# A change to a kernel

A Trainium2 kernel in Tile. Each change is traced through the code before it is run; then its result is given, and at the end why.

## The inputs

From the reference program:

~~~python
kernel_name = 'mk_adj_preln_d4_adj_128_3893f7'
~~~

The reference program's inputs, by name, type and shape:

~~~text
x: float32 [2708, 128]
adj: float32 [2708, 2708]
L1_gnn_msg_w: float32 [128, 256]
L1_gnn_msg_b: float32 [128]
L1_gnn_upd_w: float32 [128, 256]
L1_gnn_upd_b: float32 [128]
L1_gnn_ln_w: float32 [128]
L1_gnn_ln_b: float32 [128]
L2_gnn_W_msg: float32 [128, 128]
L2_gnn_b_msg: float32 [128]
L2_gnn_W_ih: float32 [384, 128]
L2_gnn_W_hh: float32 [384, 128]
L2_gnn_b_ih: float32 [384]
L2_gnn_b_hh: float32 [384]
L3_gnn_ff0_w: float32 [2, 128, 128]
L3_gnn_ff1_w: float32 [2, 128, 128]
L3_gnn_attn_w: float32 [2, 256]
L3_gnn_g1: float32 [128]
L3_gnn_b1: float32 [128]
L3_gnn_g2: float32 [128]
L3_gnn_b2: float32 [128]
~~~

## The kernel

This version passes the check below. Parts that the changes do not touch are left out, as marked.

~~~python
from contextlib import ExitStack
import concourse.bass as bass
import concourse.tile as tile
from concourse import mybir
from concourse._compat import with_exitstack
from concourse.masks import make_identity
F32 = mybir.dt.float32
BF16 = mybir.dt.bfloat16
AF = mybir.ActivationFunctionType
ALU = mybir.AluOpType
AX = mybir.AxisListType
U16 = mybir.dt.uint16
I32 = mybir.dt.int32
U8 = mybir.dt.uint8
PSUM = bass.MemoryType.PSUM
P = 128
N = 2708
D = 128
NT = (N + P - 1) // P
FULL = N // P
TAIL = N - FULL * P
CH = 512
CHUNKS = [(c, min(CH, N - c)) for c in range(0, N, CH)]
# ... lines 24 to 28 left out
NB = (N + JB - 1) // JB
S = 8
E = P
GROUPS = [(t, min(4, NT - t)) for t in range(0, NT, 4)]
# ... lines 33 to 38 left out
def listed_layers(ctx: ExitStack, tc: tile.TileContext, x, adj, w, out, flag):
    nc = tc.nc
    const = ctx.enter_context(tc.tile_pool(name="const", bufs=1))
    small = ctx.enter_context(tc.tile_pool(name="small", bufs=3))
    dram = ctx.enter_context(tc.tile_pool(name="dram", bufs=1, space=bass.MemoryType.DRAM))
    wdram = ctx.enter_context(tc.tile_pool(name="wdram", bufs=2, space=bass.MemoryType.DRAM))
    ps = ctx.enter_context(tc.tile_pool(name="ps", bufs=2, space=PSUM))
    def bank(name):
        return ps.tile([P, CH], F32, tag="ps", name=name)
    xs = const.tile([P, NT, D], F32, name="xs")
    h = const.tile([P, NT, D], F32, name="hs")
    adjT = dram.tile([P, NT, N], F32, name="adjT")
    nc.vector.memset(xs[:, NT - 1, :], 0.0)
    nc.sync.dma_start(xs[:, 0:4, :], x[0 : 4 * P, :].rearrange("(t p) d -> p t d", p=P))
    def load_rest():
        for t, k in GROUPS[1:-1]:
# ... lines 55 to 57 left out
    ident = const.tile([P, P], F32, name="ident")
    make_identity(nc, ident)
# ... lines 60 to 63 left out
    def load_columns(pool, name):
        k = w[name].shape[0] // P
        t = pool.tile([P, k], F32, name=name)
        nc.sync.dma_start(t, w[name].rearrange("(k p) -> p k", p=P), allow_slow_non_contiguous=True)
        return t
    def load_rows(pool, name):
        t = pool.tile([P, w[name].shape[0]], F32, name=name)
        nc.sync.dma_start(t, w[name].partition_broadcast(P))
        return t
# ... lines 73 to 93 left out
    def scale_rows(dst, src, rstd, shift, func):
        for q in range(len(src)):
            nc.scalar.activation(dst[q], src[q], func, bias=shift[:, q : q + 1], scale=rstd[:, q : q + 1])
# ... lines 97 to 101 left out
    def span(t, k):
        return t * P, min(k * P, N - t * P)
    def turn(dst, p, rows, k, first=0, copy=None):
        for q in range(k):
            m = size(first + q)
            nc.tensor.transpose(p[:, q * P : q * P + m], rows(q)[0:m, :], ident[0:m, 0:m])
        n = span(first, k)[1]
        (copy or nc.vector.tensor_copy)(dst, p[:, 0:n])
# ... lines 110 to 112 left out
    keep = lists.enter_context(tc.tile_pool(name="keep", bufs=1))
    val = keep.tile([P, NT, NB, S], F32, name="val")
    col = keep.tile([P, NT, NB, S], U16, name="col")
    own = keep.tile([P, NT], F32, name="own")
# ... lines 117 to 127 left out
    nc.gpsimd.tensor_copy(ident_h, ident)
    part = keep.tile([P, 1], F32, name="part")
    nc.gpsimd.iota(part, [[0, 1]], base=0, channel_multiplier=1, allow_small_or_imprecise_dtypes=True)
    before = keep.tile([P, P], BF16, name="before")
# ... lines 132 to 139 left out
    for q in range(2):
        nc.gpsimd.tensor_copy(xb[q][:, :, 4 * S : 4 * S + R], part.unsqueeze(1).to_broadcast([P, NB, R]))
# ... lines 142 to 147 left out
    hT = sumT
    with tc.tile_pool(name="l0c", bufs=1) as fix:
        offdiag = fix.tile([P, P], F32, name="offdiag")
        nc.vector.tensor_scalar(offdiag, ident, -1.0, 1.0, ALU.mult, ALU.add)
        sums = fix.tile([P, NT, len(GROUPS)], F32, name="sums")
        nc.gpsimd.memset(sums, 1.0)
        RT = NT - 4
        flat = fix.tile([P, 4, RT], F32, name="flat")
        shifts, ve, rstd, tmp = (flat[:, q, :] for q in range(4))
# ... lines 157 to 161 left out
        def sum_squares(pool):
            for t in range(4, NT):
                junk = pool.tile([P, D], F32, name="junk")
                nc.scalar.activation(
                    junk, xs[:, t, :], AF.Square, bias=shifts[:, t - 4 : t - 3], accum_out=ve[:, t - 4 : t - 3]
# ... lines 167 to 174 left out
        def normal_rows(g):
            t, k = GROUPS[g]
            scale_rows(tiles_of(h, t, k), tiles_of(xs, t, k), rstd[:, t - 4 :], shifts[:, t - 4 :], AF.Relu)
        with (
            tc.tile_pool(name="l0", bufs=2) as rows,
            tc.tile_pool(name="l0k", bufs=2) as pool,
            tc.tile_pool(name="l0t", bufs=8) as turned,
            tc.tile_pool(name="l0p", bufs=1, space=PSUM) as acc,
        ):
            accs = [acc.tile([P, CH], F32, name=f"acc{c}") for c in range(len(CHUNKS))]
# ... lines 185 to 192 left out
            def list_row_tile(n):
# ... lines 194 to 205 left out
                nc.gpsimd.tensor_tensor(marks[n][:, 0:m], a[:, d0 : d0 + m], ident[:, 0:m], ALU.mult)
# ... lines 207 to 219 left out
            def sign_sums(n):
# ... lines 221 to 223 left out
                dg = marks.pop(n)[:, 0:m]
                nc.scalar.activation(dg, dg, AF.Copy, accum_out=own[:, n : n + 1])
# ... lines 226 to 232 left out
            def turn_blocks(gi, j):
                g0, gk = GROUPS[gi]
                i0, iw = span(g0, gk)
                k = size(j)
                p = bank("p_T")
                for q in range(gk):
                    m = size(g0 + q)
                    nc.tensor.transpose(
                        p[0:k, q * P : q * P + m], sets[gi][0:m, q, j * P : j * P + k], ident[0:m, 0:m]
                    )
                aT = turned.tile([P, CH], F32, name="aT")
                nc.scalar.activation(aT[0:k, 0:iw], p[0:k, 0:iw], AF.Copy, accum_out=sums[0:k, j, gi : gi + 1])
                nc.sync.dma_start(adjT[0:k, j, i0 : i0 + iw], aT[0:k, 0:iw])
            with tc.manual_schedule():
# ... lines 247 to 250 left out
                for gi, (g0, gk) in enumerate(GROUPS):
# ... lines 252 to 262 left out
                    for j in range(NT):
                        turn_blocks(gi, j)
                        now = len(steps) * (j + 1) // NT if gk == 4 else min(len(steps), j + 1)
                        for step in steps[done:now]:
                            if not ahead:
                                aggregate_rows(*step)
                        done = now
# ... lines 270 to 276 left out
                        if j == NT - 2 and gi + 1 < len(GROUPS):
# ... lines 278 to 281 left out
                for ci, (c, cw) in enumerate(CHUNKS):
                    copy = nc.vector.tensor_copy if ci % 2 == 0 else nc.scalar.copy
                    copy(sumT[:, c : c + cw], accs[ci][:, 0:cw])
        deg = fix.tile([P, 3, NT], F32, name="deg")
        dsum, lim, fin = (deg[:, q, :] for q in range(3))
        nc.vector.reduce_sum(dsum, sums, AX.X)
        nc.vector.reciprocal(inv, dsum)
        nc.vector.tensor_scalar(lim, inv, FMAX, -FMAX, ALU.min, ALU.max)
        nc.vector.tensor_tensor(fin, lim, inv, ALU.is_equal)
        nc.vector.tensor_tensor(inv, lim, fin, ALU.mult)
    W_msgT, W_ihT, W_hhT = load(late, "W_msgT"), load(late, "W_ihT"), load(late, "W_hhT")
    b_msg, b_ih, b_hh = load_columns(late, "b_msg"), load_columns(late, "b_ih"), load_columns(late, "b_hh")
    ff0T, ff0, ff1T = load(late, "ff0T"), load(late, "ff0"), load(late, "ff1T")
    attn = load_columns(late, "attn")
    gain1, shift1, gain2, shift2 = (load_columns(late, v) for v in ("g1", "b1", "g2", "b2"))
    gate_b = late.tile([P, 2], F32, name="gate_b")
    half_b = late.tile([P, 1], F32, name="half_b")
    NX = 2 * D + 4
    w_x = late.tile([P, NX], F32, name="w_x")
    def late_weights():
        nc.vector.tensor_tensor(gate_b, b_ih[:, 0:2], b_hh[:, 0:2], ALU.add)
        nc.vector.tensor_scalar(gate_b, gate_b, 0.5, None, ALU.mult)
        nc.vector.tensor_scalar(half_b, b_hh[:, 2:3], 0.5, None, ALU.mult)
        nc.vector.tensor_copy(w_x[:, 0 : 2 * D], ff0T)
        for k in range(2):
            p = bank("p_w")[:, 0:2]
            nc.tensor.matmul(p, ff0[:, k, :], attn[:, 2 * k : 2 * k + 2], start=True, stop=True)
            nc.vector.tensor_copy(w_x[:, 2 * D + k : 2 * D + k + 1], p[:, 1:2])
            nc.vector.tensor_copy(w_x[:, 2 * D + 2 + k : 2 * D + 3 + k], p[:, 0:1])
    with (
        tc.tile_pool(name="l1c", bufs=1) as fix,
        tc.tile_pool(name="l1i", bufs=2) as work,
        tc.tile_pool(name="l1w", bufs=1) as once,
        tc.tile_pool(name="l1s", bufs=4) as selpool,
        tc.tile_pool(name="l1b", bufs=3) as three,
        tc.tile_pool(name="l1q", bufs=2) as putpool,
        tc.tile_pool(name="l1y", bufs=2, space=PSUM) as ypool,
        tc.tile_pool(name="l1m", bufs=2, space=PSUM) as mpool,
        tc.tile_pool(name="l1p", bufs=1, space=PSUM) as acc,
        tc.tile_pool(name="l1r", bufs=1, space=PSUM) as rpool,
# ... lines 322 to 331 stand in the diff
            nc.vector.tensor_tensor(rest, src, dst[0], ALU.subtract)
            nc.scalar.copy(dst[1], rest)
            nc.gpsimd.tensor_tensor(dst[2], rest, dst[1], ALU.subtract)
        state = {}
        def count_rows(t):
            some = work.tile([P, NB, S], BF16, name="some")
            nc.vector.tensor_scalar(some, val[:, t, :, :], 0.0, None, ALU.is_gt)
            with nc.allow_low_precision("counts up to 8"):
                nc.vector.reduce_sum(rows_n[:, t, :], some, AX.X)
        def compare(dst, numbers, op):
            nc.vector.tensor_tensor(
                dst.rearrange("p b (x r) -> p b x r", r=R),
                count_h.rearrange("p (x r) -> p x r", r=R).unsqueeze(1).to_broadcast([P, NB, P // R, R]),
                numbers.unsqueeze(2).to_broadcast([P, NB, P // R, R]),
                op,
            )
        def load_late(t):
            units = late_blocks[(t - 1) * AT_ONCE : t * AT_ONCE] if t > 0 else []
            if not units:
                return
            cols = work.tile([P, AT_ONCE, JB], F32, name="cols_a")
            state["late", t] = []
            for i, (n, b) in enumerate(units):
                m, k = size(n), width(b)
                nc.sync.dma_start(cols[0:m, i, 0:k], adj[n * P : n * P + m, b * JB : b * JB + k])
                state["late", t].append((n, b, cols[0:m, i, 0:k]))
        def list_late(t):
            units = state.pop(("late", t), [])
            for n, b, a in units:
                nc.vector.max(val[0 : size(n), n, b, :], a)
            for n, b, a in units:
                nc.vector.max_index(col[0 : size(n), n, b, :], val[0 : size(n), n, b, :], a)
        def rank(t):
            p = rpool.tile([P, CH], F32, tag="r", name="p_r")
            nc.tensor.matmul(p[:, 0:NB], before, rows_n[:, t, :], start=True, stop=True)
            nc.vector.tensor_copy(ends[:, t, :], p[:, 0:NB])
            nc.vector.tensor_copy(ends4, p[:, 0:NB].unsqueeze(2).to_broadcast([P, NB, R]))
        def describe(t):
            x = xb[t % 2]
            rest = once.tile([P, NB, S], F32, name="v_r")
            split([x[:, :, q * S : (q + 1) * S] for q in range(3)], val[:, t, :, :], rest)
# ... lines 373 to 383 left out
        def fetch(t, half):
# ... lines 385 to 391 left out
            nc.scalar.copy(
# ... lines 393 to 395 left out
        def place(t):
            st = state[t]
            lead = st["lead"]
            slot = work.tile([P, NB], F32, name="slot")
            nc.vector.tensor_scalar(slot, lead[:, :, R], part, -1.0, ALU.subtract, ALU.mult)
            hot = once.tile([P, NB, S], F32, name="hot")
            nc.vector.tensor_tensor(
                hot,
                count[:, 0:S].unsqueeze(1).to_broadcast([P, NB, S]),
                slot.unsqueeze(2).to_broadcast([P, NB, S]),
                ALU.is_equal,
            )
            picked = once.tile([P, NB, 4, S], F32, name="picked")
            for half, y in enumerate(st.pop("ys")):
                bs = slice(half * HB, (half + 1) * HB)
                nc.vector.tensor_tensor(
                    picked[:, bs, :, :],
                    y[:, :, 0 : 4 * S].rearrange("p b (q s) -> p b q s", s=S),
                    hot[:, bs, :].unsqueeze(2).to_broadcast([P, HB, 4, S]),
# ... lines 415 to 417 left out
            where = work.tile([P, NB], BF16, name="where")
            with nc.allow_low_precision("column numbers"):
                nc.vector.tensor_reduce(where, picked[:, :, 3, :], AX.X, ALU.max)
            nc.vector.reduce_sum(value, picked[:, :, 0:3, :], AX.XY)
            mine = work.tile([P, NB, P], BF16, name="mine")
            compare(mine, lead[:, :, 0:R], ALU.is_equal)
            st["value"], st["where"], st["mine"] = value, where, mine
        def put_values(t):
            st = state[t]
            for q, n in enumerate((HP, NB - HP)):
                st["put", q] = putpool.tile([P, n, P], F32, name=f"put{q}")
            for b in range(HP):
                nc.gpsimd.tensor_scalar(
                    st["put", 0][:, b, :], st["mine"][:, b, :], st["value"][:, b : b + 1], None, ALU.mult
                )
        def put_more(t, k):
            st = state[t]
            for b in range(HP + (NB - HP) * (k - 1) // (GB - 1), HP + (NB - HP) * k // (GB - 1)):
                nc.scalar.activation(
                    st["put", 1][:, b - HP, :], st["mine"][:, b, :], AF.Identity, scale=st["value"][:, b : b + 1]
                )
        def pass_on(t):
            st = state[t]
            p = rpool.tile([P, 2 * CH], BF16, tag="r", name="p_w")
            nc.tensor.transpose(p[0:NB, 0:E], st.pop("where"), ident_h)
            turned = work.tile([NB, E], BF16, name="where_T")
            nc.scalar.copy(turned, p[0:NB, 0:E])
            passed = wdram.tile([NB, E], BF16, name="passed")
            nc.sync.dma_start(passed, turned)
            st["spread"] = once.tile([P, NB, E], BF16, name="spread")
            nc.sync.dma_start(
                st["spread"].rearrange("p b e -> p (b e)"), passed.rearrange("b e -> (b e)").partition_broadcast(P)
            )
        def columns(t):
            st = state[t]
# ... lines 453 to 491 stand in the diff
            for b in range(b0, b0 + n):
                kb = width(b)
                for q in range(3):
                    nc.tensor.matmul(
                        p[:, b - b0, :], st["sel"][:, b, :], s3[:, q, t % 2, :], start=(q == 0), stop=False
                    )
                for q in range(3):
                    nc.tensor.matmul(
                        p[:, b - b0, :], st["cols"][0:kb, b, :], d3[0:kb, b, q, :], start=False, stop=(q == 2)
                    )
            st["p", k] = p
        def activate(t, k):
            n = min(4, NB - 4 * k)
            g = three.tile([P, 4, D], F32, name="g1")
            nc.scalar.activation(g[:, 0:n, :], state[t].pop(("p", k))[:, 0:n, :], AF.Gelu)
            state[t]["g", k] = g
        def gather(t, k):
            st = state[t]
            m = size(t)
            if k == 0 and t % 4 == 0:
                aggs[t // 4] = acc.tile([P, 4, P], F32, name="agg1")
            agg = aggs[t // 4][:, t % 4, 0:m]
# ... lines 514 to 526 stand in the diff
                aggs[g] = once.tile([D, 4, P], F32, name="aggT")
                if m < P:
                    nc.scalar.copy(aggs[g][:, 0 : k - 1, :], p[:, 0 : k - 1, :])
# ... lines 530 to 535 stand in the diff
            t, k = GROUPS[g]
            if step == 0:
                u = work.tile([P, 4, D], F32, name="u1")
                p = rpool.tile([P, CH], F32, tag="r", name="p_u")
                agg = aggs.pop(g)
                if size(t + k - 1) < P:
                    nc.vector.memset(u[:, k - 1, :], 0.0)
                for q in range(k):
                    m, c = size(t + q), (t + q) * P
                    pq = p[0:m, q * D : (q + 1) * D]
                    nc.tensor.matmul(pq, hT[:, c : c + m], upd_wT[:, 0, :], start=True, stop=False)
                    nc.tensor.matmul(pq, agg[:, q, 0:m], upd_wT[:, 1, :], start=False, stop=True)
                pv = p.rearrange("p (t d) -> p t d", t=4)
                bv = upd_b.unsqueeze(1).to_broadcast([P, 4, D])
                whole = k if size(t + k - 1) == P else k - 1
                nc.vector.tensor_tensor(u[:, 0:whole, :], pv[:, 0:whole, :], bv[:, 0:whole, :], ALU.add)
                if whole < k:
                    nc.vector.tensor_tensor(u[0:TAIL, whole, :], pv[0:TAIL, whole, :], upd_b[0:TAIL, :], ALU.add)
                ups[g] = [u]
            u = ups[g][0]
            rows = tiles_of(u, 0, k)
            if step == 1:
                nc.scalar.activation(u[:, 0:k, :], u[:, 0:k, :], AF.Gelu)
            if step == 2:
                nc.vector.tensor_tensor(u[:, 0:k, :], u[:, 0:k, :], h[:, t : t + k, :], ALU.add)
                ups[g].append(moments(rows, "n1u"))
            if step in (3, 6):
                ups[g].append(factors(*ups[g].pop()))
            if step == 4:
                scale_rows(rows, rows, *ups[g].pop(), AF.Identity)
                for v, op in ((ln_w, ALU.mult), (ln_b, ALU.add)):
                    nc.gpsimd.tensor_tensor(u[:, 0:k, :], u[:, 0:k, :], v.unsqueeze(1).to_broadcast([P, k, D]), op)
            if step == 5:
                nc.vector.tensor_tensor(xs[:, t : t + k, :], xs[:, t : t + k, :], u[:, 0:k, :], ALU.add)
                ups[g].append(moments(tiles_of(xs, t, k), "n2"))
            if step == 7:
                scale_rows(tiles_of(h, t, k), tiles_of(xs, t, k), *ups[g].pop(), AF.Relu)
                ups.pop(g)
        def updates(t):
            for g, (first, k) in enumerate(GROUPS):
                step = t - (first + k + 1)
                if 0 <= step < STEPS:
                    update(g, step)
        GB = (NB + 3) // 4
        def period(t, between=()):
            now, c, b, a = (0 <= t + q < NT for q in range(4))
            last = 0 <= t - 1 < NT
            if c and not between:
                put_values(t + 1)
            for k in range(GB):
                for step in between[k : k + 1]:
                    step()
                if now:
                    combine(t, k)
                    activate(t, k)
                if k < 2:
                    if last:
                        gather(t - 1, GB - 2 + k)
                    if k == 0 and c:
                        pass_on(t + 1)
                    if k == 1 and a:
                        rank(t + 3)
                    if k == 1 and last:
                        close_tile(t - 1)
                elif now:
                    gather(t, k - 2)
                if k in (1, 2) and b:
# ... lines 603 to 608 stand in the diff
                    if a:
                        select_rows(t + 3)
                    if now and t + 4 < NT:
                        count_rows(t + 4)
                    updates(t)
                if k > 0 and c:
                    put_more(t + 1, k)
                if k == 3 and c:
                    columns(t + 1)
                if k == 3 and b:
                    place(t + 2)
                if k == 4 and a:
                    finish_rows(t + 3)
                if k == 4:
                    load_late(t + 1)
                if k == GB - 1:
                    list_late(t)
        def spread_sums(g):
            t, k = GROUPS[g]
            p = mpool.tile([P, 4, D], F32, name="p_m")
            for q in range(k):
                m = size(t + q)
                nc.tensor.transpose(p[0:m, q, :], sumT[:, (t + q) * P : (t + q) * P + m], ident)
            state["p", g] = p
        def enter(g):
            t, k = GROUPS[g]
            p = state.pop(("p", g))
            for q in range(k):
                m = size(t + q)
                nc.vector.scalar_tensor_tensor(
                    xs[0:m, t + q, :], p[0:m, q, :], inv[0:m, t + q : t + q + 1], xs[0:m, t + q, :],
                    op0=ALU.mult, op1=ALU.add,
                )
            state["m", g] = moments(tiles_of(xs, t, k), "n1")
        def rows(g):
            t, k = GROUPS[g]
            scale_rows(tiles_of(h, t, k), tiles_of(xs, t, k), *factors(*state.pop(("m", g))), AF.Relu)
        def turn_rows(g):
            t, k = GROUPS[g]
            c, n = span(t, k)
            turn(hT[:, c : c + n], bank("p_h1"), lambda q: h[:, t + q, :], k, t, nc.scalar.copy)
        def blocks_of(g):
            return 4 * g, min(4, NB - 4 * g)
        def destinations(g):
            b0, bn = blocks_of(g)
            p = bank("p_d")
            pv = p.rearrange("p (b d) -> p b d", b=4)
            for b in range(b0, b0 + bn):
                k = width(b)
                nc.tensor.matmul(pv[0:k, b - b0, :], hT[:, b * JB : b * JB + k], msg_wT[:, 1, :], start=True, stop=True)
            whole = bn if width(b0 + bn - 1) == JB else bn - 1
            state["d", g] = [
                (pv[0:k, q0:q1, :], [d3[0:k, b0 + q0 : b0 + q1, q, :] for q in range(3)], q0, q1, k)
                for q0, q1, k in ((0, whole, JB), (whole, bn, width(NB - 1)))
                if q1 > q0
            ]
# ... lines 665 to 671 stand in the diff
                nc.scalar.copy(dst[1], r)
                nc.gpsimd.tensor_tensor(dst[2], r, dst[1], ALU.subtract)
        def fetch_both(t):
            for half in range(2):
                fetch(t, half)
        def put_rest(t):
            for k in range(1, GB):
                put_more(t, k)
        with tc.manual_schedule():
            for step, n in (
                (spread_sums, 0), (spread_sums, 1), (rank, 0), (enter, 0),
                (select_rows, 0), (describe, 0), (enter, 1), (spread_sums, 2), (rows, 0), (turn_rows, 0),
# ... lines 684 to 690 stand in the diff
                (split_destinations, 3), (put_values, 0), (destinations, 4), (put_rest, 0), (finish_rows, 2),
            ):
                step(n)
            def fourth():
                split_destinations(4)
                destinations(5)
            def fifth():
                split_destinations(5)
                put_values(1)
            period(0, (fourth, fifth))
            for t in range(1, NT + 1):
                period(t)
            for t in range(NT + 1, NT + 1 + STEPS):
                updates(t)
        lost = fix.tile([P, 3, NT], F32, name="lost1")
        nc.vector.reduce_sum(lost[:, 0, :], rows_n, AX.X)
        nc.vector.tensor_scalar(lost[:, 1, :], own, 0.0, None, ALU.is_gt)
        nc.vector.tensor_scalar(lost[:, 2, :], own, 0.0, None, ALU.is_lt)
        nc.vector.tensor_tensor(lost[:, 0, :], lost[:, 0, :], lost[:, 1, :], ALU.add)
        nc.vector.tensor_tensor(lost[:, 0, :], lost[:, 0, :], lost[:, 2, :], ALU.subtract)
        nc.vector.tensor_tensor(lost[:, 0, :], lost[:, 0, :], total, ALU.not_equal)
        nc.vector.reduce_sum(flag, lost[:, 0, :], AX.X)
        over = fix.tile([P, 2], F32, name="over1")
        many = once.tile([P, NT, NB], BF16, tag="picked", name="many")
        nc.vector.tensor_tensor(many, ends, rows_n, ALU.add)
        nc.vector.tensor_scalar(many, many, float(E), None, ALU.is_gt)
        nc.vector.reduce_sum(over[:, 0:1], many, AX.XY)
        nc.vector.tensor_scalar(many, val[:, :, :, S - 1], 0.0, None, ALU.is_gt)
        nc.vector.reduce_sum(over[:, 1:2], many, AX.XY)
        for q in range(2):
            nc.vector.tensor_tensor(flag, flag, over[:, q : q + 1], ALU.add)
    lists.close()
    l3 = ctx.enter_context(tc.tile_pool(name="l3", bufs=1))
    h3 = l3.tile([P, NT, D], F32, name="h3")
    mask = l3.tile([P, NT, N], U8, name="mask")
# ... lines 726 to 731 left out
    nc.vector.tensor_copy(ident_8, ident)
# ... lines 733 to 751 left out
    def weigh(run, unit, pool):
        c, n = span(*run)
# ... lines 754 to 761 left out
    def products(run, numbers, pool, ahead, before=None):
# ... lines 763 to 794 left out
    def banks_of(run, numbers):
        return [
            accs.tile([P, CH], F32, tag=f"acc{b}", name="att")[:, 0 : 3 * (D + 1)].rearrange("p (s d) -> p s d", s=3)
# ... lines 798 to 811 left out
    def evacuate(run, banks):
# ... lines 813 to 819 left out
        while s < 2 * rn:
# ... lines 821 to 826 left out
            copy = nc.vector.tensor_copy if s // 3 % 3 == 2 else nc.scalar.copy
            copy(res[0:m, s : s + k, :], banks[s // 3][0:m, s % 3 : s % 3 + k, :])
# ... lines 829 to 831 left out
    def close(run, sums, first):
        res, inv3, whole = sums
        k0 = min(2, run[1] - first)
        t0 = run[0] + first
        n = 2 * k0
        att = out_pool.tile([P, 4, D], F32, name="att_s")
        for s in range(n):
            i = s % 2 * run[1] + first + s // 2
# ... lines 840 to 849 left out
        scale_rows(rows, rows, *factors(*mv), AF.Identity)
        yield 4
        p = bank("p_aT")
        for s in range(n):
            nc.tensor.transpose(p[:, s * P : (s + 1) * P], att[:, s, :], ident)
        spend(0.25 * n)
        zT = out_pool.tile([P, 4, P], F32, name="z4T")
        nc.scalar.activation(
            zT[:, 0:n, :], p.rearrange("p (s i) -> p s i", s=4)[:, 0:n, :], AF.Identity, bias=shift2, scale=gain2
# ... lines 859 to 869 left out
        nc.scalar.activation(el, v, AF.Relu, scale=-1.0)
        nc.scalar.activation(po, v, AF.Relu, scale=0.5)
        nc.scalar.activation(el, el, AF.Exp, scale=-1.0)
# ... lines 873 to 885 left out
    def close_run(run, sums, apart=9):
        for first in range(0, run[1], 2):
            follow(close(run, sums, first))
            yield apart
    with (
        tc.tile_pool(name="l2a", bufs=3) as apool,
        tc.tile_pool(name="l2g", bufs=1) as pool,
        tc.tile_pool(name="l2z", bufs=2) as zpool,
        tc.tile_pool(name="l3v", bufs=4) as vpool,
        tc.manual_schedule(),
    ):
        def aggregate(t0, k0, pa, j0):
            c, n = span(t0, k0)
            jn = min(PIECE, NT - j0)
            a = apool.tile([P, PIECE, CH], F32, name="a2")
# ... lines 901 to 911 left out
            for j in range(j0, j0 + jn):
# ... lines 913 to 916 left out
                spend(n / CH)
                advance()
        def finish_chunk(t0, k0, pa):
            c, n = span(t0, k0)
            u = n / CH
            aggc = pool.tile([D, CH], F32, tag="t2", name="aggc")
            nc.scalar.copy(aggc[:, 0:n], pa[:, 0:n])
            hc = zpool.tile([D, CH], F32, name="hc")
            turn(hc[:, 0:n], bank("p_h2"), lambda q: h[:, t0 + q, :], k0, t0, nc.scalar.copy)
# ... lines 926 to 933 left out
            msg = pool.tile([D, CH], F32, name="msg")
            nc.scalar.activation(msg[:, 0:n], p[:, 0:n], AF.Relu, bias=b_msg[:, 0:1])
            prz = [accs.tile([P, CH], F32, tag=f"acc{2 + k}", name="p_rz") for k in range(2)]
            ph = accs.tile([P, CH], F32, tag="acc4", name="p_hn")
            pi = accs.tile([P, CH], F32, tag="acc5", name="p_in")
            nc.tensor.matmul(ph[:, 0:n], W_hhT[:, 2 * D : 3 * D], hc[:, 0:n], start=True, stop=True)
            half_n = pool.tile([D, CH], F32, tag="t1", name="half_n")
            nc.scalar.activation(half_n[:, 0:n], ph[:, 0:n], AF.Identity, bias=half_b, scale=0.5)
            for k in range(2):
                nc.tensor.matmul(prz[k][:, 0:n], W_hhT[:, k * D : (k + 1) * D], hc[:, 0:n], start=True, stop=False)
            gate = pool.tile([D, 2, CH], F32, name="gate")
            for k in range(2):
                nc.tensor.matmul(prz[k][:, 0:n], W_ihT[:, k * D : (k + 1) * D], msg[:, 0:n], start=False, stop=True)
                nc.scalar.activation(gate[:, k, 0:n], prz[k][:, 0:n], AF.Tanh, bias=gate_b[:, k : k + 1], scale=0.5)
            nc.tensor.matmul(pi[:, 0:n], W_ihT[:, 2 * D : 3 * D], msg[:, 0:n], start=True, stop=True)
            spend(7 * u)
            nn = pool.tile([D, CH], F32, tag="t2", name="nn")
# ... lines 951 to 954 left out
            nc.scalar.activation(nn[:, 0:n], nn[:, 0:n], AF.Tanh, bias=b_ih[:, 2:3])
            yield 2
            y = pool.tile([D, CH], F32, tag="t1", name="y2")
# ... lines 958 to 963 left out
            for q in range(k0):
                m = size(t0 + q)
                nc.tensor.transpose(p[0:m, q * D : (q + 1) * D], y[:, q * P : q * P + m], ident)
            spend(u)
            for q0, q1, m in ((0, whole, P), (whole, k0, TAIL)):
                if q1 > q0:
                    xv = xs[0:m, t0 + q0 : t0 + q1, :]
                    pv = p[0:m, q0 * D : q1 * D].rearrange("p (q d) -> p q d", d=D)
                    nc.vector.tensor_tensor(xv, xv, pv, ALU.add)
# ... lines 973 to 980 left out
            scale_rows(tiles_of(z, 0, k0), h_rows, *factors(*mv), AF.Identity)
            yield 4
            zT = zpool.tile([D, CH], F32, name="z3T")
            turn(
                zT[:, 0:n], bank("p_z"), lambda q: z[:, q, :], k0, t0,
                lambda dst, src: nc.scalar.activation(dst, src, AF.Identity, bias=shift1, scale=gain1),
# ... lines 987 to 989 left out
            for q in range(k0):
# ... lines 991 to 995 left out
                nc.scalar.activation(hv[0:m, t, :, D], p[0:m, 2 * D : 2 * D + 2], AF.Exp, scale=0.01)
                nc.scalar.activation(lift[0:m, t, :], p[0:m, 2 * D : 2 * D + 2], AF.Exp, scale=0.99)
                nc.scalar.copy(score[0:m, t, :], p[0:m, 2 * D : NX])
# ... lines 999 to 1005 left out
            nc.scalar.activation(
                own_e[:, 0 : 2 * k0].rearrange("p (k t) -> p k t", k=2),
                score[:, t0 : t0 + k0, 2:4].rearrange("p t k -> p k t"), AF.Exp, scale=-0.99,
# ... lines 1009 to 1011 left out
            nc.tensor.transpose(p[0 : 2 * k0, 0:P], own_e[:, 0 : 2 * k0], ident)
            turned = zpool.tile([8, P], F32, name="own_T")
            nc.scalar.copy(turned[0 : 2 * k0, :], p[0 : 2 * k0, 0:P])
            passed = wdram.tile([8, P], F32, name="own_d")
            nc.scalar.dma_start(passed[0 : 2 * k0, :], turned[0 : 2 * k0, :])
            yield 6
            for k in range(2):
                nc.scalar.dma_start(
                    row[:, k, c : c + n],
                    passed[k * k0 : (k + 1) * k0, :].rearrange("t i -> (t i)")[0:n].partition_broadcast(P),
                )
        for g, (t0, k0) in enumerate(GROUPS):
            pa = accs.tile([P, CH], F32, tag=f"acc{g % 2}", name="p_agg")
# ... lines 1025 to 1040 left out
    with tc.tile_pool(name="l3w", bufs=5) as wpool, tc.manual_schedule():
# ... lines 1042 to 1051 left out
def dense_layers(ctx: ExitStack, tc: tile.TileContext, x, adj, w, out):
    nc = tc.nc
    const = ctx.enter_context(tc.tile_pool(name="const", bufs=1))
    small = ctx.enter_context(tc.tile_pool(name="small", bufs=4))
    ps = ctx.enter_context(tc.tile_pool(name="ps", bufs=2, space=PSUM))
    def bank(name):
        return ps.tile([P, CH], F32, tag="ps", name=name)
# ... lines 1059 to 1065 left out
    ident = const.tile([P, P], F32, name="ident")
    make_identity(nc, ident)
    offdiag = const.tile([P, P], F32, name="offdiag")
    nc.vector.tensor_scalar(offdiag, ident, -1.0, 1.0, ALU.mult, ALU.add)
# ... lines 1070 to 1075 left out
    def load_columns(name):
        k = w[name].shape[0] // P
        t = const.tile([P, k], F32, name=name)
        nc.scalar.dma_start(t, w[name].rearrange("(k p) -> p k", p=P), allow_slow_non_contiguous=True)
        return t
    def load_rows(name):
        t = const.tile([P, w[name].shape[0]], F32, name=name)
        nc.scalar.dma_start(t, w[name].partition_broadcast(P))
        return t
    msg_wT, upd_wT = load_matrix("msg_wT"), load_matrix("upd_wT")
    W_msgT, W_ihT, W_hhT = load_matrix("W_msgT"), load_matrix("W_ihT"), load_matrix("W_hhT")
    ff0T, ff1T = load_matrix("ff0T"), load_matrix("ff1T")
    msg_b, b_msg = load_columns("msg_b"), load_columns("b_msg")
    b_ih, b_hh = load_columns("b_ih"), load_columns("b_hh")
    attn = load_columns("attn")
    upd_b, ln_w, ln_b = load_rows("upd_b"), load_rows("ln_w"), load_rows("ln_b")
    g1, b1, g2, b2 = load_rows("g1"), load_rows("b1"), load_rows("g2"), load_rows("b2")
    def over_groups(v, groups):
        return v.unsqueeze(1).to_broadcast([P, groups, D])
    def layer_norm(dst, src, groups, relu=False, gain=None, shift=None):
        with tc.tile_pool(name="ln", bufs=1) as pool:
# ... lines 1097 to 1102 left out
            nc.vector.tensor_tensor(xc, src, mean.unsqueeze(2).to_broadcast([P, groups, D]), ALU.add)
# ... lines 1104 to 1112 left out
            scale = rstd.unsqueeze(2).to_broadcast([P, groups, D])
            if relu:
                nc.vector.scalar_tensor_tensor(dst, xc, 0.0, scale, op0=ALU.max, op1=ALU.mult)
            elif gain is None:
                nc.vector.tensor_tensor(dst, xc, scale, ALU.mult)
            else:
                nc.vector.tensor_tensor(xc, xc, scale, ALU.mult)
                nc.vector.tensor_tensor(xc, xc, over_groups(gain, groups), ALU.mult)
                nc.vector.tensor_tensor(dst, xc, over_groups(shift, groups), ALU.add)
    def rows_to_T(dst, rows):
        for t0 in range(0, NT, 4):
            p = bank("p_rT")
            ts_ = range(t0, min(t0 + 4, NT))
            for k, t in enumerate(ts_):
                nc.tensor.transpose(p[:, k * P : k * P + size(t)], rows[0 : size(t), t, :], ident[0 : size(t), 0 : size(t)])
            c = min(4 * P, N - t0 * P)
            nc.vector.tensor_copy(dst[:, t0 * P : t0 * P + c], p[:, 0:c])
    def block_T(dst, src, n, evacuate):
        for t0 in range(0, NT, 4):
            p = bank("p_bT")
            ts_ = list(range(t0, min(t0 + 4, NT)))
            for k, t in enumerate(ts_):
                nc.tensor.transpose(p[0 : size(t), k * P : k * P + n], src[0:n, t * P : t * P + size(t)], ident[0:n, 0:n])
            pv = p.rearrange("p (k n) -> p k n", n=P)
            whole = sum(size(t) == P for t in ts_)
            evacuate(dst[:, t0 : t0 + whole, 0:n], pv[:, 0:whole, 0:n])
            if whole < len(ts_):
                evacuate(dst[0:TAIL, FULL, 0:n], pv[0:TAIL, whole, 0:n])
    layer_norm(h, xs, NT, relu=True)
    with tc.tile_pool(name="l0", bufs=3) as pool, tc.tile_pool(name="l0p", bufs=6, space=PSUM) as acc:
        G = 3
        for e0 in range(0, NT, G):
# ... lines 1145 to 1153 left out
            accs = [acc.tile([P, D + 1], F32, tag="acc", name="acc0") for _ in es]
# ... lines 1155 to 1174 left out
    layer_norm(h, xs, NT, relu=True)
    with tc.tile_pool(name="l1", bufs=1) as keep:
        hT = keep.tile([D, N], F32, name="hT1")
        sT = keep.tile([D, N], F32, name="sT")
        dT = keep.tile([D, N], F32, name="dT")
        agg = keep.tile([D, 2, N], F32, name="agg1")
        rows_to_T(hT, h)
        for c, n in CHUNKS:
            p = bank("p_s")
            nc.tensor.matmul(p[:, 0:n], msg_wT[:, 0, :], hT[:, c : c + n], start=True, stop=True)
            nc.scalar.activation(sT[:, c : c + n], p[:, 0:n], AF.Identity, bias=msg_b[:, 0:1])
            p = bank("p_d")
            nc.tensor.matmul(p[:, 0:n], msg_wT[:, 1, :], hT[:, c : c + n], start=True, stop=True)
            nc.vector.tensor_copy(dT[:, c : c + n], p[:, 0:n])
        with (
            tc.tile_pool(name="l1a", bufs=1) as apool,
            tc.tile_pool(name="l1s", bufs=2) as spool,
            tc.tile_pool(name="l1r", bufs=3) as rpool,
            tc.tile_pool(name="l1g", bufs=3) as gpool,
            tc.tile_pool(name="l1p", bufs=2, space=PSUM) as bpool,
        ):
            for t in range(NT):
# ... lines 1197 to 1204 left out
                for r0 in range(0, m, 4):
                    rows = rpool.tile([P, N], BF16, name="rows")
                    for q in range(4):
                        nc.sync.dma_start(rows[32 * q : 32 * q + 3, :], parts[r0 + q : r0 + q + 1, :, :])
                    for q in range(4):
                        i = t * P + r0 + q
                        g = gpool.tile([P, N], F32, name="g")
                        nc.scalar.activation(g, dT, AF.Gelu, bias=sT[:, i : i + 1])
                        for s in range(2):
                            b = bpool.tile([P, 3 * CH], F32, name="b")
                            for c in range(0, HALF, CH):
                                n = min(CH, HALF - c)
# ... lines 1217 to 1224 left out
                            nc.vector.scalar_tensor_tensor(
                                gh, b[:, 0:HALF], 1.0, gh, op0=ALU.mult, op1=ALU.mult,
                                accum_out=agg[:, s, i : i + 1],
                            )
        nc.vector.tensor_tensor(agg[:, 0, :], agg[:, 0, :], agg[:, 1, :], ALU.add)
        u = keep.tile([P, NT, D], F32, name="u1")
        nc.vector.memset(u[:, NT - 1, :], 0.0)
        for t in range(NT):
            m, c = size(t), t * P
            p = bank("p_u")
            nc.tensor.matmul(p[0:m, 0:D], hT[:, c : c + m], upd_wT[:, 0, :], start=True, stop=False)
            nc.tensor.matmul(p[0:m, 0:D], agg[:, 0, c : c + m], upd_wT[:, 1, :], start=False, stop=True)
            nc.vector.tensor_tensor(u[0:m, t, :], p[0:m, 0:D], upd_b[0:m, :], ALU.add)
        nc.scalar.activation(u, u, AF.Gelu)
        nc.vector.tensor_tensor(u, u, h, ALU.add)
        layer_norm(u, u, NT, gain=ln_w, shift=ln_b)
        nc.vector.tensor_tensor(xs, xs, u, ALU.add)
    layer_norm(h, xs, NT, relu=True)
    with tc.tile_pool(name="l2", bufs=1) as keep:
        hT = keep.tile([D, N], F32, name="hT2")
        aggT = keep.tile([D, N], F32, name="agg2")
        rows_to_T(hT, h)
        bias = keep.tile([P, 2], F32, name="bias2")
        nc.vector.tensor_tensor(bias, b_ih[:, 0:2], b_hh[:, 0:2], ALU.add)
        with (
            tc.tile_pool(name="l2a", bufs=3) as apool,
            tc.tile_pool(name="l2t", bufs=2) as tpool,
            tc.tile_pool(name="l2p", bufs=2, space=PSUM) as acc,
        ):
            for t in range(NT):
# ... lines 1255 to 1258 left out
                block_T(aT, a, m, nc.vector.tensor_copy if t % 2 else nc.scalar.copy)
# ... lines 1260 to 1263 left out
                nc.vector.tensor_copy(aggT[:, t * P : t * P + m], p[:, 0:m])
        with tc.tile_pool(name="l2g", bufs=2) as pool, tc.tile_pool(name="l2q", bufs=1, space=PSUM) as gates:
            for c, n in CHUNKS:
                hc = hT[:, c : c + n]
                p = bank("p_m")
                nc.tensor.matmul(p[:, 0:n], W_msgT, aggT[:, c : c + n], start=True, stop=True)
                msg = pool.tile([P, CH], F32, name="msg")
                nc.scalar.activation(msg[:, 0:n], p[:, 0:n], AF.Relu, bias=b_msg[:, 0:1])
                rz = []
                for k in range(2):
                    p = gates.tile([P, CH], F32, name=f"p_rz{k}")
                    nc.tensor.matmul(p[:, 0:n], W_ihT[:, k * D : (k + 1) * D], msg[:, 0:n], start=True, stop=False)
                    nc.tensor.matmul(p[:, 0:n], W_hhT[:, k * D : (k + 1) * D], hc, start=False, stop=True)
                    gate = pool.tile([P, CH], F32, name=f"gate{k}")
                    nc.scalar.activation(gate[:, 0:n], p[:, 0:n], AF.Sigmoid, bias=bias[:, k : k + 1])
                    rz.append(gate)
                r, z = rz
                pi = gates.tile([P, CH], F32, name="p_in")
                nc.tensor.matmul(pi[:, 0:n], W_ihT[:, 2 * D : 3 * D], msg[:, 0:n], start=True, stop=True)
                ph = gates.tile([P, CH], F32, name="p_hn")
                nc.tensor.matmul(ph[:, 0:n], W_hhT[:, 2 * D : 3 * D], hc, start=True, stop=True)
                nn = pool.tile([P, CH], F32, name="nn")
# ... lines 1286 to 1289 left out
                nc.scalar.activation(nn[:, 0:n], nn[:, 0:n], AF.Tanh, bias=b_ih[:, 2:3])
                y = pool.tile([P, CH], F32, name="y2")
# ... lines 1292 to 1294 left out
                for k in range((n + P - 1) // P):
# ... lines 1296 to 1298 left out
                    nc.tensor.transpose(p[0:m, 0:D], y[:, k * P : k * P + m], ident)
                    nc.vector.tensor_tensor(xs[0:m, t, :], xs[0:m, t, :], p[0:m, 0:D], ALU.add)
    layer_norm(h, xs, NT, relu=True)
    with tc.tile_pool(name="l3", bufs=1) as keep:
# ... lines 1303 to 1307 left out
        with tc.tile_pool(name="l3n", bufs=1) as pre:
# ... lines 1309 to 1317 left out
            for k in range(2):
                hhT = pre.tile([D, N], F32, name="hhT")
                for c, n in CHUNKS:
# ... lines 1321 to 1324 left out
                    nc.scalar.copy(hhT[:, c : c + n], p[:, 0:n])
                spread = pre.tile([P, P], F32, name="spread")
                nc.vector.tensor_copy(spread, attn[:, 2 * k + 1 : 2 * k + 2].to_broadcast([P, P]))
# ... lines 1328 to 1338 left out
        with (
            tc.tile_pool(name="l3a", bufs=2) as apool,
            tc.tile_pool(name="l3e", bufs=3) as epool,
            tc.tile_pool(name="l3t", bufs=2) as tpool,
            tc.tile_pool(name="l3p", bufs=2, space=PSUM) as acc,
        ):
            for t in range(NT):
# ... lines 1346 to 1351 left out
                for k in range(2):
# ... lines 1353 to 1362 left out
                    nc.scalar.activation(ev, ev, AF.Identity, bias=s)
                    nc.vector.scalar_tensor_tensor(ev, ev, 0.01, ev, op0=ALU.mult, op1=ALU.max)
                    nc.scalar.activation(ev, ev, AF.Exp, bias=low, accum_out=total)
                    nc.vector.reciprocal(inv, total)
                    eT = tpool.tile([P, NT, P], F32, name="eT")
                    block_T(eT, e, m, nc.scalar.copy)
# ... lines 1369 to 1379 left out
        with tc.tile_pool(name="l3o", bufs=3) as pool:
            for t in range(NT):
                m = size(t)
                p = bank("p_aT")
                for k in range(2):
                    nc.tensor.transpose(p[:, k * P : k * P + m], att[0:m, t, k, :], ident[0:m, 0:m])
# ... lines 1386 to 1406 left out
def kernel(**inputs):
# ... lines 1408 to 1415 left out
    laid_out = {
        "x": inputs["x"],
        "adj": inputs["adj"],
        "msg_wT": halves_T(inputs["L1_gnn_msg_w"]),
        "msg_b": inputs["L1_gnn_msg_b"],
# ... lines 1421 to 1446 left out
    with tile.TileContext(nc) as tc:
        with tc.tile_pool(name="flag", bufs=1) as pool:
# ... lines 1449 to 1451 left out
            with tc.tile_pool(name="flagp", bufs=1, space=PSUM) as one:
# ... lines 1453 to 1462 left out
~~~

## The check

Each version is built for the chip and then run in the instruction-level simulator with its race detector on. The run must end, and the outputs must be finite and agree with the reference within bounds. A version can fail by a data race, a semaphore race, a deadlock, NaN or inf, wrong values, a read of memory that it has not written, or a refusal by the build. The simulator fills memory that was never written with NaN and refuses most reads of bytes that still belong to an earlier tile. Tile gives a tile its slot at its first write; tiles of one tag take their slots in the order in which the code first writes them, while other ready work may be reordered; a deadlock over slots is found when the kernel is built.

## Change 1, to the kernel above

~~~diff
--- before.py
+++ after.py
@@ -322,10 +322,9 @@
     ):
         msg_wT, upd_wT = load(fix, "msg_wT"), load(fix, "upd_wT")
         upd_b, ln_w, ln_b = load_rows(fix, "upd_b"), load_rows(fix, "ln_w"), load_rows(fix, "ln_b")
-        msg_b = load_rows(fix, "msg_b")
-        src_self = fix.tile([P, 2, D], F32, name="src_self")
-        nc.vector.tensor_copy(src_self[:, 0, :], msg_wT[:, 0, :])
-        nc.vector.tensor_tensor(src_self[:, 1, :], msg_wT[:, 0, :], msg_wT[:, 1, :], ALU.add)
+        msg_b, msg_b1 = load_rows(fix, "msg_b"), load_columns(fix, "msg_b")
+        w_self = fix.tile([P, D], F32, name="w_self")
+        nc.gpsimd.tensor_tensor(w_self, msg_wT[:, 0, :], msg_wT[:, 1, :], ALU.add)
         d3 = fix.tile([P, NB, 3, D], BF16, name="d3")
         def split(dst, src, rest):
             nc.scalar.copy(dst[0], src)
@@ -453,39 +452,54 @@
             st["cols"] = work.tile([P, NB, E], BF16, name="cols")
             nc.vector.tensor_scalar(st["cols"], st.pop("spread"), part, None, ALU.is_equal)
         own_rows, aggs = {}, {}
+        own_dram = dram.tile([NT, P], F32, name="own_dram")
+        def turn_own(_):
+            p = rpool.tile([P, CH], F32, tag="r", name="p_own")
+            nc.tensor.transpose(p[0:NT, 0:P], own, ident)
+            turned = once.tile([NT, P], F32, name="own_T1")
+            nc.scalar.copy(turned, p[0:NT, 0:P])
+            nc.sync.dma_start(own_dram, turned)
+        def load_own(g):
+            t, k = GROUPS[g]
+            n = span(t, k)[1]
+            own_cols[g] = once.tile([P, CH], F32, name="own_b")
+            nc.sync.dma_start(
+                own_cols[g][:, 0:n],
+                own_dram[t : t + k, :].rearrange("t i -> (t i)")[0:n].partition_broadcast(P),
+            )
+        def self_messages(g):
+            c, n = span(*GROUPS[g])
+            p = rpool.tile([P, CH], F32, tag="r", name="p_self")
+            nc.tensor.matmul(p[:, 0:n], w_self, hT[:, c : c + n], start=True, stop=True)
+            selfs[g] = once.tile([D, CH], F32, name="gs")
+            nc.scalar.activation(selfs[g][:, 0:n], p[:, 0:n], AF.Gelu, bias=msg_b1)
+        def weigh_selfs(g):
+            n = span(*GROUPS[g])[1]
+            nc.gpsimd.tensor_tensor(selfs[g][:, 0:n], selfs[g][:, 0:n], own_cols.pop(g)[:, 0:n], ALU.mult)
+        own_cols, selfs = {}, {}
         def sources(k):
             p = rpool.tile([P, CH], F32, tag="r", name="p_s")
-            pv = p.rearrange("p (t c d) -> p t c d", t=2, c=2)
-            sb = once.tile([P, 2, 2, D], F32, name="sb")
+            pv = p[:, 0 : 2 * D].rearrange("p (t d) -> p t d", t=2)
+            sb = once.tile([P, 2, D], F32, name="sb")
             m = size(2 * k + 1)
             if m < P:
-                nc.vector.memset(sb[:, 1, :, :], 0.0)
+                nc.vector.memset(sb[:, 1, :], 0.0)
             for q in range(2):
                 c, mq = (2 * k + q) * P, size(2 * k + q)
-                nc.tensor.matmul(
-                    p[0:mq, q * 2 * D : (q + 1) * 2 * D], hT[:, c : c + mq],
-                    src_self.rearrange("p c d -> p (c d)"), start=True, stop=True,
-                )
-            bv = msg_b.unsqueeze(1).to_broadcast([P, 2, D])
+                nc.tensor.matmul(pv[0:mq, q, :], hT[:, c : c + mq], msg_wT[:, 0, :], start=True, stop=True)
             if m == P:
-                bv = msg_b.unsqueeze(1).unsqueeze(1).to_broadcast([P, 2, 2, D])
-                nc.vector.tensor_tensor(sb, pv, bv, ALU.add)
+                nc.vector.tensor_tensor(sb, pv, msg_b.unsqueeze(1).to_broadcast([P, 2, D]), ALU.add)
             else:
                 for q in range(2):
                     mq = size(2 * k + q)
-                    nc.vector.tensor_tensor(sb[0:mq, q, :, :], pv[0:mq, q, :, :], bv[0:mq, :, :], ALU.add)
+                    nc.vector.tensor_tensor(sb[0:mq, q, :], pv[0:mq, q, :], msg_b[0:mq, :], ALU.add)
             s3 = three.tile([P, 3, 2, D], BF16, name="s3")
             rest = once.tile([P, 2, D], F32, name="s_r")
-            split([s3[:, q, :, :] for q in range(3)], sb[:, :, 0, :], rest)
-            gs = three.tile([P, 2, D], F32, name="gs")
-            nc.scalar.activation(gs, sb[:, :, 1, :], AF.Gelu)
-            for q in range(2):
-                t = 2 * k + q
-                nc.scalar.activation(gs[:, q, :], gs[:, q, :], AF.Identity, scale=own[:, t : t + 1])
-            own_rows[k] = s3, gs
+            split([s3[:, q, :, :] for q in range(3)], sb, rest)
+            own_rows[k] = s3
         def combine(t, k):
             st = state[t]
-            s3 = own_rows[t // 2][0]
+            s3 = own_rows[t // 2]
             b0 = 4 * k
             n = min(4, NB - b0)
             p = mpool.tile([P, 4, D], F32, name="p_m")
@@ -514,13 +528,11 @@
             g = st.pop(("g", k))
             for b in range(4 * k, min(4 * k + 4, NB)):
                 put = (st["put", 0][:, b, 0:m] if b < HP else st["put", 1][:, b - HP, 0:m])
-                nc.tensor.matmul(agg, g[:, b - 4 * k, :], put, start=(b == 0), stop=False)
+                nc.tensor.matmul(agg, g[:, b - 4 * k, :], put, start=(b == 0), stop=(b == NB - 1))
         def close_tile(t):
             state.pop(t)
             m = size(t)
             g = t // 4
-            gs = own_rows[t // 2][1]
-            nc.tensor.matmul(aggs[g][:, t % 4, 0:m], gs[0:m, t % 2, :], ident[0:m, 0:m], start=False, stop=True)
             first, k = GROUPS[g]
             if t == first + k - 1:
                 p = aggs[g]
@@ -530,6 +542,9 @@
                     nc.scalar.copy(aggs[g][:, k - 1, 0:m], p[:, k - 1, 0:m])
                 else:
                     nc.scalar.copy(aggs[g][:, 0:k, :], p[:, 0:k, :])
+                n = span(first, k)[1]
+                flat = aggs[g].rearrange("d t i -> d (t i)")[:, 0:n]
+                nc.gpsimd.tensor_tensor(flat, flat, selfs.pop(g)[:, 0:n], ALU.add)
         STEPS = 8
         ups = {}
         def update(g, step):
@@ -603,6 +618,12 @@
                     fetch(t + 2, k - 1)
                 if k == 1 and a:
                     describe(t + 3)
+                if k == 2 and now and t % 4 == 1:
+                    self_messages(t // 4)
+                if k == GB - 1 and now and t % 4 == 1:
+                    weigh_selfs(t // 4)
+                if k == 2 and now and t % 4 == 0:
+                    load_own(t // 4)
                 if k == 2:
                     if now and t % 2 == 0 and t + 2 < NT:
                         sources(t // 2 + 1)
@@ -665,7 +686,7 @@
             for src, dst, q0, q1, k in state["d", g]:
                 nc.scalar.copy(dst[0], src)
         def split_destinations(g):
-            rest = once.tile([P, 4, D], F32, tag="sb", name="d_r")
+            rest = once.tile([P, 4, D], F32, tag="aggT", name="d_r")
             for src, dst, q0, q1, k in state.pop(("d", g)):
                 r = rest[0:k, q0:q1, :]
                 nc.vector.tensor_tensor(r, src, dst[0], ALU.subtract)
@@ -684,7 +705,7 @@
                 (rows, 1), (destinations, 0), (turn_rows, 1),
                 (finish_rows, 0), (fetch_both, 0), (rank, 1), (enter, 2), (spread_sums, 3), (select_rows, 1),
                 (split_destinations, 0), (destinations, 1), (describe, 1), (rows, 2), (turn_rows, 2),
-                (place, 0), (pass_on, 0), (sources, 0), (enter, 3), (spread_sums, 4), (split_destinations, 1),
+                (place, 0), (pass_on, 0), (turn_own, 0), (sources, 0), (enter, 3), (spread_sums, 4), (split_destinations, 1),
                 (destinations, 2), (rows, 3), (turn_rows, 3), (finish_rows, 1), (fetch_both, 1), (enter, 4),
                 (spread_sums, 5), (columns, 0), (place, 1), (split_destinations, 2), (destinations, 3), (rows, 4),
                 (turn_rows, 4), (enter, 5), (rank, 2), (select_rows, 2), (rows, 5), (turn_rows, 5), (describe, 2),
~~~

### Trace

1. The diff, hunk by hunk.
 - Setup: `src_self` goes. `msg_b1 = load_columns(fix, "msg_b")` and `w_self` [128,128] F32 on GpSimd arrive in pool `fix` ("l1c", bufs=1).
 - Before `sources`: DRAM tile `own_dram` [22,128]; `turn_own`, `load_own`, `self_messages`, `weigh_selfs`; tiles `own_T1`, `own_b`, `gs` in `once` (bufs=1); `p_own`, `p_self` in `rpool`, tag "r".
 - `sources`: `sb` shrinks to [128,2,128], `gs` leaves `three`, `own_rows[k]` becomes `s3` alone.
 - `gather`: `stop` moves to b == NB-1. `close_tile`: the identity matmul goes; a GpSimd add into `aggT` comes.
 - `period`: three calls at k = 2 and k = GB-1.
 - `split_destinations`: tag "sb" becomes "aggT". Prologue list: `(turn_own, 0)`.

2. Constants. N = 2708 gives NT = 22, TAIL = 20, and GROUPS (0,4), (4,4), (8,4), (12,4), (16,4), (20,2). The prologue and `fourth` reach `destinations(5)`, so NB lies in 21..24 and GB = 6; k runs 0..5.

3. Arithmetic of the self term. Formerly h_i·(Wsrc+Wdst)+b went through Gelu, was scaled by own per row, and was added transposed by the identity matmul. Now `nc.tensor.matmul(p[:, 0:n], w_self, hT[:, c : c + n], ...)` gives w_self.T @ hT, that is [d, i] directly. The bias must be per d, hence a column [128,1], and own must be spread along i. The layout [d, i] matches `aggs[g]` [D,4,P] flattened. For g=5, c=2560 and n=148, so `flat[:, 0:148]` covers tile 20 whole and 20 columns of tile 21, which the tail branch copies. The values agree.

4. Does own reach `own_b` correctly? `nc.tensor.transpose(p[0:NT, 0:P], own, ident)` takes [128,22] to [22,128]; ScalarE copies it to SBUF, a DMA stores it, `load_own` reads it back as `"t i -> (t i)"`. Every `own` column is written on all partitions by `accum_out=own[:, n : n + 1]`, since `dg` takes `[:, 0:m]`. The store and load meet on one DRAM tile, the same dependency tracking that serves `passed`. The lines filling the tail rows of `a` are left out.

5. Lifetimes in `once`. `load_own(0)` runs at t=0, `self_messages(0)` at t=1 k=2, `weigh_selfs(0)` at t=1 k=5, and `close_tile(3)` pops `selfs[0]` at t=4 k=1. `self_messages(1)` follows at t=5. In the middle, g=3 loads at t=12, forms at t=13 and pops at t=16. Last, g=5 loads at t=20, forms at t=21 (`now` still true) and pops at t=22. One slot each suffices, in the right order.

6. "aggT" shared with `d_r`. `split_destinations(5)` is in `fifth`, inside `period(0)`. The first `aggT` write is `close_tile(3)` in period 4. Both tiles are 2048 bytes per partition. No overlap.

7. PSUM. `p_self` uses n ≤ 512 fp32, exactly one bank. In `gather`, each tile's group still starts at b=0 and now ends at the last block. Groups sit in disjoint columns and run one after another; the Trainium skill's PSUM page says first_mm clears bits, not data, so finished columns keep their sums. Setting the stop mark earlier has no hardware effect there. GpSimd's new operands (`w_self`, `gs`, `own_b`, `aggT`) are all SBUF, as that page demands.

8. Which slot does `msg_b1` own? `load_rows(fix, "msg_b")` does `pool.tile([P, w[name].shape[0]], F32, name=name)`; `load_columns(fix, "msg_b")` does `pool.tile([P, k], F32, name=name)`. Both pass name "msg_b" to the same pool and neither passes a tag. Does the name act as the tag? In the unchanged code, `accs = [acc.tile([P, CH], F32, name=f"acc{c}") ...]` keeps six banks alive together in a bufs=1 pool with no variable per tile. `load_rows` also keeps `upd_b`, `ln_w` and `ln_b` alive from the one local variable `t` in bufs=1 `fix`. `tag="picked"` is likewise aimed at a tile named "picked". So an untagged tile here takes its name as tag, and the [128,128] row tile and the [128,1] column tile share one slot.

9. Following that slot. The first write is the row DMA, the second the column DMA. The second must wait until the row tile is released, after its last reader: the `tensor_tensor(sb, pv, msg_b...)` of `sources`. The calls are `sources(0)` in the prologue and `sources(t // 2 + 1)` for even t with t+2 < 22, so t=0 gives 1 and t=18 gives 10. Tile 21 has 20 rows and belongs to k=10; hT supplies it. The row tile is therefore held until period 18.

10. What needs the column tile earlier? `self_messages(0)` at t=1, k=2 reads `bias=msg_b1` in its Gelu. That Gelu also reads `p_self`, of `rpool` tag "r" with bufs=1, so its bank is not freed until the Gelu is done. The next "r" tiles, up to `sources(2)` at t=2 and `sources(10)` at t=18, are first written after it. Hence: column DMA waits for `sources(10)`; `sources(10)` waits for "r" to pass through `p_self`; `p_self` waits for the Gelu; the Gelu waits for the column DMA. The cycle is closed.

11. Could reordering break it? Tiles of one tag are first written in code order, so neither the "msg_b" pair nor the "r" sequence can swap. The column DMA also sits on `nc.sync` ahead of the `passed` and `adj` loads, which would stall as well. No printed line frees the row tile early.

12. Weighing. Data flow, lifetimes, PSUM groups and operand legality close. The shared "msg_b" slot makes a cycle on every schedule, found when slots are assigned at build, before any value could matter. The one weak link is the name serving as tag, which steps 8's live-together tiles support. The forecast is a deadlock.

Verdict before the run: it deadlocks (chance of passing: 7 in 100).

### Result

The version deadlocked.

~~~text
DeadlockException: Deadlock detected!
Tile msg_b_2600 (needed by I-2601, InstDMACopy from kernel.py::67) is waiting for a slot of tag 'msg_b' (without tag= or offset=, a tile's tag is its name) of pool 'l1c' (bufs=1); all of that tag's slots are held by msg_b_2598.
Tile p_m_3586 (needed by I-3587, InstMatmult from kernel.py::509) is waiting for a slot of tag 'p_m' (without tag= or offset=, a tile's tag is its name) of pool 'l1m' (bufs=2); all of that tag's slots are held by p_m_3498, p_m_3547.
If the tiles on a line above must be live at the same time, raise bufs= for their tag or give some of them another tag.
  line 1468, in kernel: with tile.TileContext(nc) as tc:
~~~

## Trying a fix

Steps 8 to 10 found this fault: msg_b_2598 is the row tile that holds the one slot of tag 'msg_b' in pool 'l1c', and msg_b_2600, written by the copy at line 67 in load_columns, is the column tile that waits. A repair has to give the column tile a slot of its own.

~~~diff
--- before.py
+++ after.py
@@ -323,5 +323,7 @@
         msg_wT, upd_wT = load(fix, "msg_wT"), load(fix, "upd_wT")
         upd_b, ln_w, ln_b = load_rows(fix, "upd_b"), load_rows(fix, "ln_w"), load_rows(fix, "ln_b")
-        msg_b, msg_b1 = load_rows(fix, "msg_b"), load_columns(fix, "msg_b")
+        msg_b = load_rows(fix, "msg_b")
+        msg_b1 = fix.tile([P, 1], F32, name="msg_b1")
+        nc.sync.dma_start(msg_b1, w["msg_b"].rearrange("(k p) -> p k", p=P), allow_slow_non_contiguous=True)
         w_self = fix.tile([P, D], F32, name="w_self")
         nc.gpsimd.tensor_tensor(w_self, msg_wT[:, 0, :], msg_wT[:, 1, :], ALU.add)
~~~

The column tile msg_b1 has its own name, hence its own tag and slot, so its DMA does not wait for the row tile's release and the Gelu of self_messages can run. The shape [128, 1] matches one column of 128 values. The new risk is space: one more small slot in l1c, beside a net saving from the removed src_self and the smaller sb. A second fault in the own_b or aggT lifetimes could still be hidden, but steps 5 and 6 trace both as closed. Chance of passing: 84 in 100.

The patched version passed the check.

The run confirms that a slot of its own for the column tile ends the deadlock; for the check the patch cures the fault, though the patched version was not run on a chip. It gives up neither an overlap nor any part of the change. "a net saving" leaves out other tiles: per partition `w_self`, `own_b`, `gs` and `own_T1` add 5120 bytes, as many as the change removes, before `msg_b1`.

## Why change 1 failed

The rule that decides the case is that a tile without tag= or offset= takes its name as its tag, which the message states outright. In a pool with one slot per tag, a second such tile of the same name therefore waits for the last use of the first.

Before the change these lines were safe because `load_rows(fix, "msg_b")` was the only load of that name in its pool, so its long life delayed no other tile.

On a chip. The build stops while the instructions are being ordered, so no program exists and nothing reaches a chip.

The trace in hindsight. Step 8 decided it; the naming rule it inferred from `acc{c}` and `tag="picked"` is stated by the message. Step 9's release point recounts correctly. Step 10 closed the cycle through the one-slot tag "r"; the message shows the jam at 'p_m', a wait the trace did not name. Likely the held tiles are those of period 1's k=3 and k=4, whose Gelus in `activate` follow the blocked Gelu on ScalarE.

Step 11's remark that the loads on `nc.sync` "would stall as well" is likely wrong. If the held 'p_m' tiles are those of period 1, the matmuls of `combine` in period 0 had been placed, and they need `cols`, made from the `spread` DMA that `pass_on` issues on `nc.sync` after I-2601 in the code. The cycle does not rest on the remark.

Step 4 rested partly on left-out lines, the tail rows of `a`. The patched version changes only how `msg_b1` is made, and its pass settles the doubts on `own_dram`, "aggT" and the moved `stop` in the simulator.

To carry over. When a change adds an untagged tile, for instance by loading a weight again through a helper that names tiles after the weight, check whether its pool already has a tile of that name. If the pool has one slot per tag, the second tile waits for the last use of the first, and the build deadlocks when that last use in turn waits for something that needs the second.
